# First loads of the mixing stage issued at the end of the attention stage, into buffers allocated from the other end of SBUF

A Trainium2 kernel in raw Bass, reviewed for correctness before it was run.

## The reference

~~~python
import numpy as np
import jax
import jax.numpy as jnp
def _softmax(x, axis=-1):
    return jax.nn.softmax(x, axis=axis)
def _gelu(x):
    return jax.nn.gelu(x, approximate=True)
def _silu(x):
    return jax.nn.silu(x)
def _sigmoid(x):
    return jax.nn.sigmoid(x)
def _layernorm(x, axis=-1, eps=1e-05):
    m = jnp.mean(x, axis=axis, keepdims=True)
    v = jnp.var(x, axis=axis, keepdims=True)
    return (x - m) / jnp.sqrt(v + eps)
def _scatter_add(tgt, idx, src, axis=0):
    return tgt.at[idx].add(src)
def _segment_sum(src, seg, n):
    return jax.ops.segment_sum(src, seg, n)
kernel_name = 'mk_flamingo_gated_d1_seqx_r4_e72141'
def setup_inputs(seed: int=0):
    np.random.seed(seed)
    _w = jnp.asarray
    def _rec_inputs():
        import jax
        import jax.numpy as jnp
        _rk = jax.random.key(seed)
        x = -0.0002928 + 1 * jax.random.normal(jax.random.fold_in(_rk, 1), (8, 512, 256), jnp.float32)
        _lenS = 512 - jax.random.randint(jax.random.fold_in(_rk, 7), (8,), 0, max(1, 512 // 4) + 1, jnp.int32)
        _lenS2 = 1601 - jax.random.randint(jax.random.fold_in(_rk, 8), (8,), 0, max(1, 1601 // 4) + 1, jnp.int32)
        _ctx_512P = jax.random.normal(jax.random.fold_in(_rk, 11), (8, 16, 128), jnp.float32)
        _ctx_512c = jax.random.dirichlet(jax.random.fold_in(_rk, 511), 0.3 * jnp.ones((16,), jnp.float32), (8, 1601))
        _ctx_512t = jnp.einsum('bsk,bkd->bsd', _ctx_512c, _ctx_512P)
        _ctx_512t = _ctx_512t * jax.lax.rsqrt(jnp.mean(jnp.square(_ctx_512t)) + 1e-12) * 0.953939
        ctx_512 = 0.00222621 + 0.99962 * (_ctx_512t + 0.3 * jax.random.normal(jax.random.fold_in(_rk, 611), (8, 1601, 128), jnp.float32))
        _g = jax.random.normal(jax.random.fold_in(_rk, 9001), (2, 1), jnp.float32)
        _g = jnp.sign(_g) * jnp.maximum(jnp.abs(_g), 1.0) + (_g == 0) * 1.0
        g_xattn = _g[0]
        g_ffn = _g[1]
        return (x, ctx_512, g_xattn, g_ffn)
    x, ctx_512, g_xattn, g_ffn = _rec_inputs()
    def _L0_xattn_setup():
        import jax, jax.numpy as jnp
        import numpy as np
        B, T, TC, C, CC, H = (2, 512, 128, 256, 128, 16)
        D = C // H
        def _heads(t):
            b, l, _ = t.shape
            return t.reshape(b, l, H, D).transpose(0, 2, 1, 3)
        key = jax.random.key(seed)
        ks = jax.random.split(key, 18)
        w = lambda k, i, o: jax.random.normal(k, (i, o), jnp.float32) / np.sqrt(i).astype(np.float32)
        return {'x': jax.random.normal(ks[0], (B, T, C), jnp.float32), 'cross_input': jax.random.normal(ks[1], (B, TC, CC), jnp.float32), 'Wk': w(ks[2], C, C), 'bk': jnp.zeros((C,), jnp.float32), 'Wq': w(ks[3], C, C), 'bq': jnp.zeros((C,), jnp.float32), 'Wv': w(ks[4], C, C), 'bv': jnp.zeros((C,), jnp.float32), 'Wck': w(ks[5], CC, C), 'bck': jnp.zeros((C,), jnp.float32), 'Wcq': w(ks[6], C, C), 'bcq': jnp.zeros((C,), jnp.float32), 'Wcv': w(ks[7], CC, C), 'bcv': jnp.zeros((C,), jnp.float32), 'Wp': w(ks[8], C, C), 'bp': jnp.zeros((C,), jnp.float32)}
    _L0_xattn_all = _L0_xattn_setup()
    _L0_xattn_in = {k: v for k, v in _L0_xattn_all.items() if k in ('Wk', 'bk', 'Wq', 'bq', 'Wv', 'bv', 'Wck', 'bck', 'Wcq', 'bcq', 'Wcv', 'bcv', 'Wp', 'bp')}
    del _L0_xattn_all
    def _L0_ffn_setup():
        import jax, jax.numpy as jnp
        import numpy as np
        H, I, E, NS, C = (256, 256, 6, 2, 2)
        TOPK = 2
        TEMP = 1.0
        EPS = 1e-06
        key = jax.random.key(seed)
        ks = jax.random.split(key, 20)
        sd = 0.02
        inp = {'x': jax.random.normal(ks[0], (4, 512, H), jnp.float32), 'router_W': jax.random.normal(ks[1], (C, H, E), jnp.float32) * sd, 'router_b': jax.random.normal(ks[2], (C, E), jnp.float32) * sd, 'gate_bias': jax.random.normal(ks[3], (C, E), jnp.float32) * sd, 'exp_Wup': jax.random.normal(ks[4], (E, H, I), jnp.float32) * sd, 'exp_bup': jnp.zeros((E, I), jnp.float32), 'exp_Wg': jax.random.normal(ks[5], (E, I, I), jnp.float32) * sd, 'exp_bg': jnp.zeros((E, I), jnp.float32), 'exp_Wdown': jax.random.normal(ks[6], (E, I, H), jnp.float32) * sd, 'exp_bdown': jnp.zeros((E, H), jnp.float32), 'share_Wup': jax.random.normal(ks[7], (H, NS * I), jnp.float32) * sd, 'share_bup': jnp.zeros((NS * I,), jnp.float32), 'share_Wg': jax.random.normal(ks[8], (I, I), jnp.float32) * sd, 'share_bg': jnp.zeros((I,), jnp.float32), 'share_Wdown': jax.random.normal(ks[9], (I, H), jnp.float32) * sd, 'share_bdown': jnp.zeros((H,), jnp.float32), 'norm_w': jnp.ones((C, H), jnp.float32)}
        return inp
    _L0_ffn_all = _L0_ffn_setup()
    _L0_ffn_in = {k: v for k, v in _L0_ffn_all.items() if k in ('router_W', 'router_b', 'gate_bias', 'exp_Wup', 'exp_bup', 'exp_Wg', 'exp_bg', 'exp_Wdown', 'exp_bdown', 'share_Wup', 'share_bup', 'share_Wg', 'share_bg', 'share_Wdown', 'share_bdown', 'norm_w')}
    del _L0_ffn_all
    return {'x': x, 'ctx_512': ctx_512, 'g_xattn': g_xattn, 'g_ffn': g_ffn, 'L0_xattn_Wk': _L0_xattn_in['Wk'], 'L0_xattn_bk': _L0_xattn_in['bk'], 'L0_xattn_Wq': _L0_xattn_in['Wq'], 'L0_xattn_bq': _L0_xattn_in['bq'], 'L0_xattn_Wv': _L0_xattn_in['Wv'], 'L0_xattn_bv': _L0_xattn_in['bv'], 'L0_xattn_Wck': _L0_xattn_in['Wck'], 'L0_xattn_bck': _L0_xattn_in['bck'], 'L0_xattn_Wcq': _L0_xattn_in['Wcq'], 'L0_xattn_bcq': _L0_xattn_in['bcq'], 'L0_xattn_Wcv': _L0_xattn_in['Wcv'], 'L0_xattn_bcv': _L0_xattn_in['bcv'], 'L0_xattn_Wp': _L0_xattn_in['Wp'], 'L0_xattn_bp': _L0_xattn_in['bp'], 'L0_ffn_router_W': _L0_ffn_in['router_W'], 'L0_ffn_router_b': _L0_ffn_in['router_b'], 'L0_ffn_gate_bias': _L0_ffn_in['gate_bias'], 'L0_ffn_exp_Wup': _L0_ffn_in['exp_Wup'], 'L0_ffn_exp_bup': _L0_ffn_in['exp_bup'], 'L0_ffn_exp_Wg': _L0_ffn_in['exp_Wg'], 'L0_ffn_exp_bg': _L0_ffn_in['exp_bg'], 'L0_ffn_exp_Wdown': _L0_ffn_in['exp_Wdown'], 'L0_ffn_exp_bdown': _L0_ffn_in['exp_bdown'], 'L0_ffn_share_Wup': _L0_ffn_in['share_Wup'], 'L0_ffn_share_bup': _L0_ffn_in['share_bup'], 'L0_ffn_share_Wg': _L0_ffn_in['share_Wg'], 'L0_ffn_share_bg': _L0_ffn_in['share_bg'], 'L0_ffn_share_Wdown': _L0_ffn_in['share_Wdown'], 'L0_ffn_share_bdown': _L0_ffn_in['share_bdown'], 'L0_ffn_norm_w': _L0_ffn_in['norm_w']}
def reference(x, ctx_512, g_xattn, g_ffn, L0_xattn_Wk, L0_xattn_bk, L0_xattn_Wq, L0_xattn_bq, L0_xattn_Wv, L0_xattn_bv, L0_xattn_Wck, L0_xattn_bck, L0_xattn_Wcq, L0_xattn_bcq, L0_xattn_Wcv, L0_xattn_bcv, L0_xattn_Wp, L0_xattn_bp, L0_ffn_router_W, L0_ffn_router_b, L0_ffn_gate_bias, L0_ffn_exp_Wup, L0_ffn_exp_bup, L0_ffn_exp_Wg, L0_ffn_exp_bg, L0_ffn_exp_Wdown, L0_ffn_exp_bdown, L0_ffn_share_Wup, L0_ffn_share_bup, L0_ffn_share_Wg, L0_ffn_share_bg, L0_ffn_share_Wdown, L0_ffn_share_bdown, L0_ffn_norm_w):
    import jax
    import jax.numpy as jnp
    def _L0_xattn_ref(x, cross_input, Wk, bk, Wq, bq, Wv, bv, Wck, bck, Wcq, bcq, Wcv, bcv, Wp, bp):
        import jax, jax.numpy as jnp
        import numpy as np
        B, T, TC, C, CC, H = (2, 512, 128, 256, 128, 16)
        D = C // H
        def _heads(t):
            b, l, _ = t.shape
            return t.reshape(b, l, H, D).transpose(0, 2, 1, 3)
        scale = np.float32(1.0 / np.sqrt(D))
        q = _heads(x @ Wq + bq)
        k = _heads(x @ Wk + bk)
        v = _heads(x @ Wv + bv)
        att = jnp.einsum('bhqd,bhkd->bhqk', q, k) * scale
        causal = jnp.tril(jnp.ones((T, T), bool))
        att = jnp.where(causal[None, None], att, -jnp.inf)
        y = jnp.einsum('bhqk,bhkd->bhqd', jax.nn.softmax(att, axis=-1), v)
        qc = _heads(x @ Wcq + bcq)
        kc = _heads(cross_input @ Wck + bck)
        vc = _heads(cross_input @ Wcv + bcv)
        attc = jnp.einsum('bhqd,bhkd->bhqk', qc, kc) * scale
        y = y + jnp.einsum('bhqk,bhkd->bhqd', jax.nn.softmax(attc, axis=-1), vc)
        y = y.transpose(0, 2, 1, 3).reshape(x.shape[0], T, C)
        return y @ Wp + bp
    def _L0_ffn_ref(x, router_W, router_b, gate_bias, exp_Wup, exp_bup, exp_Wg, exp_bg, exp_Wdown, exp_bdown, share_Wup, share_bup, share_Wg, share_bg, share_Wdown, share_bdown, norm_w):
        import jax, jax.numpy as jnp
        import numpy as np
        H, I, E, NS, C = (256, 256, 6, 2, 2)
        TOPK = 2
        TEMP = 1.0
        EPS = 1e-06
        B, S, Hd = x.shape
        xf = x.reshape(-1, Hd)
        for j in range(C):
            residual = xf
            gate = (xf @ router_W[j] + router_b[j]) / TEMP
            biased = gate + gate_bias[j]
            _, ids = jax.lax.top_k(biased, TOPK)
            sel = (ids[:, :, None] == jnp.arange(E)[None, None, :]).any(axis=1)
            weights = jax.nn.softmax(jnp.where(sel, gate, -jnp.inf), axis=-1)
            h = jnp.einsum('nh,ehi->eni', xf, exp_Wup) + exp_bup[:, None, :]
            h = jax.nn.silu(jnp.einsum('eni,eij->enj', h, exp_Wg) + exp_bg[:, None, :]) * h
            eo = jnp.einsum('eni,eih->enh', h, exp_Wdown) + exp_bdown[:, None, :]
            combined = jnp.einsum('ne,enh->nh', weights, eo)
            s = (xf @ share_Wup + share_bup).reshape(-1, NS, I)
            s = jax.nn.silu(s @ share_Wg + share_bg) * s
            share_out = (s @ share_Wdown + share_bdown).sum(axis=1)
            z = combined + share_out
            y = residual + z
            y = y * jax.lax.rsqrt(jnp.mean(y * y, axis=-1, keepdims=True) + EPS) * norm_w[j]
            xf = y
        return xf.reshape(B, S, Hd)
    x = x + jnp.tanh(g_xattn[0]) * _L0_xattn_ref(_layernorm(x, axis=-1), ctx_512, L0_xattn_Wk, L0_xattn_bk, L0_xattn_Wq, L0_xattn_bq, L0_xattn_Wv, L0_xattn_bv, L0_xattn_Wck, L0_xattn_bck, L0_xattn_Wcq, L0_xattn_bcq, L0_xattn_Wcv, L0_xattn_bcv, L0_xattn_Wp, L0_xattn_bp)
    x = x + jnp.tanh(g_ffn[0]) * _L0_ffn_ref(_layernorm(x, axis=-1), L0_ffn_router_W, L0_ffn_router_b, L0_ffn_gate_bias, L0_ffn_exp_Wup, L0_ffn_exp_bup, L0_ffn_exp_Wg, L0_ffn_exp_bg, L0_ffn_exp_Wdown, L0_ffn_exp_bdown, L0_ffn_share_Wup, L0_ffn_share_bup, L0_ffn_share_Wg, L0_ffn_share_bg, L0_ffn_share_Wdown, L0_ffn_share_bdown, L0_ffn_norm_w)
    return x
_drawn_inputs = setup_inputs
def setup_inputs(seed=0):
    import zlib
    import numpy as np
    out = dict(_drawn_inputs(seed))
    spreads = {'L0_xattn_bk': (0.0, 0.8),
     'L0_xattn_bq': (0.0, 0.453),
     'L0_xattn_bv': (0.0, 0.1),
     'L0_xattn_bck': (0.0, 0.8),
     'L0_xattn_bcq': (0.0, 0.334),
     'L0_xattn_bcv': (0.0, 0.1),
     'L0_xattn_bp': (0.0, 0.1),
     'L0_ffn_exp_bup': (0.0, 0.8),
     'L0_ffn_exp_bg': (0.0, 0.602),
     'L0_ffn_exp_bdown': (0.0, 0.1),
     'L0_ffn_share_bup': (0.0, 0.506),
     'L0_ffn_share_bg': (0.0, 0.289),
     'L0_ffn_share_bdown': (0.0, 0.1),
     'L0_ffn_norm_w': (1.0, 0.2)}
    factors = {'L0_ffn_exp_Wup': 3.325, 'L0_ffn_exp_Wg': 4.328, 'L0_ffn_exp_Wdown': 3.128}
    for name, (base, spread) in spreads.items():
        noise = np.random.default_rng([zlib.crc32(name.encode()), seed]).standard_normal(out[name].shape)
        drawn = base * np.exp(spread * noise) if base else spread * noise
        out[name] = jnp.asarray(drawn.astype(out[name].dtype))
    for name, factor in factors.items():
        out[name] = (out[name] * factor).astype(out[name].dtype)
    return out
~~~

## The kernel before

This version passed the check below.

Parts that the change does not touch are left out, as marked.

~~~python
from contextlib import ExitStack
import numpy as np
import concourse.bass as bass
import concourse.mybir as mybir
from concourse.alu_op_type import AluOpType as ALU
ACT = mybir.ActivationFunctionType
AX = mybir.AxisListType
F32, F32R, BF16 = mybir.dt.float32, mybir.dt.float32r, mybir.dt.bfloat16
P = 128
B, T, C = 8, 512, 256
H, D = 16, 16
TC, CC = 1601, 128
KC = C // P
QT = T // P
G = 4
NG = H // G
NI = B * NG
GC = G * D
NK = T + TC
CTXT = -(-TC // P)
NKT = QT + CTXT
LASTK = TC - (CTXT - 1) * P
TCE = TC + TC % 2
SCALE = 1.0 / float(np.sqrt(D))
NEG = -3.0e38
NE, NS, NL, IW = 6, 2, 2, 256
NX = NE + NS
LN_EPS, RMS_EPS = 1e-5, 1e-6
QPART = [0, 0, 1]
KPART = [0, 1, 0]
KROWS = D * len(QPART)
NKE = NK + NK % 2
def bcast(ap, n, axis):
    shape = list(ap.shape)
    shape[axis] = n
    return ap.to_broadcast(shape)
class Res:
    def __init__(self, nc, ctx, prefix):
        self.nc, self.ctx, self.prefix, self.spare, self.sems = nc, ctx, prefix, {}, []
    def sb(self, name, shape, dt=F32):
        return self.ctx.enter_context(self.nc.sbuf_tensor(self.prefix + name, shape, dt))
    def ps(self, name, shape, dt=F32):
        return self.ctx.enter_context(self.nc.psum_tensor(self.prefix + name, shape, dt))
    def sem(self, name):
        s = self.ctx.enter_context(self.nc.semaphore(self.prefix + name))
        self.sems.append(s)
        return s
    def prime(self, credit=()):
        extra = dict(credit)
        with self.nc.Block() as block:
            def share(k):
                def body(eng):
                    for s in self.sems[k::4]:
                        eng.sem_inc(s, 1 + extra.get(s.name, 0))
                return body
            for k, engine in enumerate((block.gpsimd, block.vector, block.scalar, block.sync)):
                engine(share(k))
    def carrier(self, eng):
        if id(eng) not in self.spare:
            self.spare[id(eng)] = self.sem(f"spare{len(self.spare)}")
        eng.sem_inc(self.spare[id(eng)], 1)
def mm3(pe, out, wH, wL, xH, xL, start, stop):
    pe.matmul(out, wL, xH, start=start, stop=False)
    pe.matmul(out, wH, xL, start=False, stop=False)
    return pe.matmul(out, wH, xH, start=False, stop=stop)
WRITES = ("q0", "q1", "k0", "k1", "c0", "c1", "v")
def written(tag, batches):
    return (64 if tag == "v" else 32) * batches + 1
class Constants:
    STEPS = 3 + 1 + 8
    def __init__(self, r_, a):
        self.a = a
        self.idf = r_.sb("idf", [P, P])
        self.idm, self.mqm = r_.sb("idm", [P, 2, P], BF16), r_.sb("mqm", [P, 2, P], BF16)
        self.tg, self.graw = r_.sb("tg", [P, 2]), r_.sb("graw", [P, 2])
        self.s_g, self.s_m = r_.sem("g"), r_.sem("m")
    def load(self, sp):
        for n, g in enumerate(("g_xattn", "g_ffn")):
            sp.dma_start(self.graw[:, n:n + 1], self.a[g].rearrange("(o c) -> o c", o=1).to_broadcast([P, 1])
                         ).then_inc(self.s_g, 16)
    def identity(self, pool):
        pool.memset(self.idf[:, :], 1.0).then_inc(self.s_m, 1)
        pool.wait_ge(self.s_m, 1)
        pool.affine_select(out=self.idf[:, :], in_=self.idf[:, :], compare_op=ALU.is_equal, fill=0.0, base=0,
# ... lines 85 to 102 left out
class First:
    def __init__(self, r_):
        self.K, self.Q = r_.sb("K0", [P, 2, NKE], F32R), r_.sb("Q0", [P, 2, 2, T], F32R)
        self.vraw = r_.sb("vraw0", [P, NKT, GC])
# ... lines 107 to 116 left out
    def load_zeros(self, eng):
# ... lines 118 to 120 left out
        for h in range(2):
            eng.dma_start(self.Q[64 * h + KROWS:64 * h + 64, :, :, :].bitcast(F32), self.zero[:, :, :, :]).then_inc(self.s_ld, 16)
    def load_rows(self, eng, h, r, QS, KS):
        rows = slice(64 * h + r * D, 64 * h + (r + 1) * D)
        eng.dma_start(self.K[rows, :, 0:NK].bitcast(F32),
                      KS[KPART[r]].rearrange("(i p h d) c -> i h d p c", i=NI, p=2, h=2)[0, h]).then_inc(self.s_ld, 16)
        q = QS[QPART[r]].rearrange("(i p h d) (k c) -> i h k d p c", i=NI, p=2, h=2, k=2)
        for kind in range(2):
            eng.dma_start(self.Q[rows, kind].bitcast(F32), q[0, h, kind]).then_inc(self.s_ld, 16)
    def load_values(self, eng, VS):
        eng.dma_start(self.vraw[:, :, :], VS[0]).then_inc(self.s_vld, 16)
def stage_project(nc, a, QS, KS, VS, const, first):
    with ExitStack() as ctx:
# ... lines 134 to 149 left out
        NBANK = 6
# ... lines 151 to 161 left out
        CH = [402, 400, 400, 400]
        outs = [("q", 0, 0, "q0"), ("q", 1, 0, "q0"), ("q", 0, 1, "q1"), ("q", 1, 1, "q1"),
                ("k", 2, 0, "k0"), ("k", 2, 1, "k1"), ("vs", 0), ("vs", 2)]
        NSELF = len(outs)
# ... lines 166 to 171 left out
        NO = len(outs)
# ... lines 173 to 175 left out
        NSP = len(split)
# ... lines 177 to 186 left out
        with nc.Block() as block:
            @block.sync
            def _(sp):
                sp.dma_start(xin[:, :, :], a["x"][0].rearrange("(t p) c -> p t c", p=P)).then_inc(s_x, 16)
                for n, w in enumerate(("Wq", "Wcq", "Wk", "Wv")):
                    sp.dma_start(wraw[:, n], a[w].rearrange("(k p) n -> p k n", p=P)).then_inc(s_w[min(n, 2)], 16)
                sp.dma_start(bcol[:, :, :], a["bcol"]).then_inc(s_bias, 16)
                sp.dma_start(ctxr[:, 0:TC], a["ctxT"][0]).then_inc(s_c, 16)
                for n, w in enumerate(("Wck", "Wcv")):
                    sp.dma_start(craw[:, n], a[w]).then_inc(s_w[2], 16)
                for n, w in enumerate(("bv", "bcv")):
                    sp.dma_start(bvrow[:, n], a[w].rearrange("(o c) -> o c", o=1).to_broadcast([P, C])).then_inc(s_bias, 16)
                const.load(sp)
                def write(b, tag):
# ... lines 201 to 211 left out
                def body(b, more, more2):
# ... lines 213 to 221 left out
                    for g in range(NG):
                        dst = VS.rearrange("(b g) p t c -> b g p t c", b=B)[bass.ds(b, 1), g]
                        sp.dma_start(dst.rearrange("o p t c -> (o p) t c"), vbuf[:, g]).then_inc(s_wr["v"], 16)
                load_x(1)
                with sp.Fori(0, B - 2) as b:
# ... lines 227 to 245 left out
            def _(dve):
                dve.wait_ge(s_cst, 4)
                def weight_low(n):
                    dve.wait_ge(s_wH, n + 2)
                    if n < 4:
                        dve.tensor_tensor(wL[:, n], wraw[:, n], wH[:, n].bitcast(F32), ALU.subtract).then_inc(s_wL, 1)
                    else:
                        dve.tensor_tensor(cL[:, n - 4], craw[:, n - 4], cH[:, n - 4].bitcast(F32), ALU.subtract).then_inc(s_wL, 1)
                def statistics(n):
                    dve.wait_ge(s_x, 16 * (n + 1) + 1)
# ... lines 256 to 323 left out
            def _(act):
                def weight_high(n):
                    act.wait_ge(s_w[min(n, 2)], 16 * (4 if n >= 2 else 1) + 1)
                    if n < 4:
                        act.activation(wH[:, n], wraw[:, n], ACT.Copy).then_inc(s_wH, 1)
                    else:
                        act.activation(cH[:, n - 4], craw[:, n - 4], ACT.Copy).then_inc(s_wH, 1)
                for n in range(2):
                    weight_high(n)
# ... lines 333 to 337 left out
                def ctx_high(n):
# ... lines 339 to 341 left out
                    act.activation(ctxH[:, :], ctxr[:, :], ACT.Copy).then_inc(s_ctxH, 1)
                def body(b, more, early=None):
                    seen = set()
                    for k, o in enumerate(outs):
# ... lines 346 to 374 left out
            def _(pe):
# ... lines 376 to 384 left out
                def body(b, more):
                    for k, o in enumerate(outs):
# ... lines 387 to 393 left out
                        if k in weight:
                            pe.wait_ge(s_wL, weight[k] + 2)
                        prev = k - NBANK if k >= NBANK else max(i for i in range(NO) if i % NBANK == k) - NO
                        pe.wait_ge(s_fin, NO * (b + 1) + prev + 2)
# ... lines 398 to 413 left out
                                      ctxL[:, at:at + n], True, True)
                        else:
                            for i in range(2):
                                tt = o[1] + i
                                if tt >= CTXT:
                                    continue
                                rows = LASTK if tt == CTXT - 1 else P
                                tok = slice(tt * P, tt * P + rows)
                                ins = mm3(pe, bank[0:rows, i * C:(i + 1) * C], ctxH[:, tok], ctxL[:, tok],
                                          cH[:, 1, :], cL[:, 1, :], True, True)
                        ins.then_inc(s_out, 1)
                transpose_x(0)
                with pe.Fori(0, B - 1) as b:
                    body(b, True)
                body(B - 1, False)
def stage_attend(nc, a, QS, KS, VS, YS, XS, XR, idf, idm, mqm, first):
    with ExitStack() as ctx:
        r_ = Res(nc, ctx, "at_")
        NU, NP, NB = 3, 3, 3
        K = [first.K] + [r_.sb(f"K{u}", [P, 2, NKE], F32R) for u in range(1, NU)]
        Q = [first.Q] + [r_.sb(f"Q{u}", [P, 2, 2, T], F32R) for u in range(1, NU)]
        vraw = [first.vraw, r_.sb("vraw1", [P, NKT, GC])]
        V = [r_.sb(f"V{u}", [P, NKT, G, 2 * D]) for u in range(2)]
        Pt = [r_.sb(f"P{u}", [P, G, T]) for u in range(NP)]
        zero, part, mx = first.zero, first.part, first.mx
        sh = [r_.sb(f"sh{k}", [G * QT, 2, P], F32R) for k in range(2)]
        O = [r_.sb(f"O{k}", [P, T]) for k in range(2)]
        den = r_.sb("den", [P, 2, QT, G])
        yk = [r_.sb(f"y{k}", [P, QT, G, D]) for k in range(2)]
        ysum = [r_.sb(f"ysum{u}", [P, QT, GC]) for u in range(2)]
        ST = [r_.ps(f"ST{i}", [P, T]) for i in range(NB)]
        R = [r_.ps(f"R{i}", [P, 2, T]) for i in range(2)]
        OP = r_.ps("OP", [P, T])
# ... lines 447 to 453 left out
        SELF, CROSS = 0, 1
        LAST = NKT - 1
        NST = NKT * G
        LOADS = 20
        XC = 402
        XOFF = [0, 400, 800, TC - XC]
        mtiles = [("x", p, q, c) for p in range(2) for q in range(QT) for c in range(4)]
        NMX = len(mtiles)
        mtiles += [("s", p, q) for p in range(2) for q in range(QT)]
        NM = len(mtiles)
# ... lines 464 to 516 left out
        with nc.Block() as block:
            @block.sync
            def _(sp):
                def load(n):
                    u = n % NU
                    if n >= NU:
# ... lines 523 to 536 left out
                def load_values(n):
                    if n >= 2:
                        sp.wait_ge(s_v, n - 1)
                    sp.dma_start(vraw[n % 2][:, :, :], VS[n]).then_inc(s_vld[n % 2], 16)
                def shift_rows(n, kind):
                    sp.wait_ge(s_drain, slot["SHIFT", n, kind] + 1)
# ... lines 543 to 547 left out
                def store(n):
                    sp.wait_ge(s_ya, n + 1)
                    sp.dma_start(YS[n // NG, :, :, n % NG * GC:(n % NG + 1) * GC], ysum[n % 2][:, :, :]).then_inc(s_yst[n % 2], 16)
                for n in WRITES:
                    sp.wait_ge(first.s_wr[n], written(n, B))
                load(1)
                load_values(1)
# ... lines 555 to 560 left out
                                         zero[:, :, :, :].rearrange("r k p c -> r (k p c)")).then_inc(s_xs, 16)
                for n in range(NI):
                    if n + 2 < NI:
                        load(n + 2)
                        load_values(n + 2)
                    clear(n)
                    if n % NG == 1:
                        b = n // NG
                        sp.dma_start(XR[:, b * QT:(b + 1) * QT, :], a["x"][b].rearrange("(t p) c -> p t c", p=P)
                                     ).then_inc(s_xr, 16)
                    shift_rows(n, SELF)
                    if n >= 1:
                        store(n - 1)
                    if n + 1 < NI:
                        shift_rows(n + 1, CROSS)
                store(NI - 1)
                for u in range(2):
                    sp.wait_ge(s_yst[u], 16 * (NI // 2))
                sp.wait_ge(s_xs, sum(16 * (dst.shape[0] // P) for dst in XS))
                sp.wait_ge(s_xr, 16 * B)
            @block.gpsimd
            def _(pool):
                for n in WRITES:
                    pool.wait_ge(first.s_wr[n], written(n, B))
                for u in range(2):
                    pool.memset(V[u][:, :, :, D:2 * D], 1.0).then_inc(s_one, 1)
                def ones(n):
                    for h in range(2):
                        pool.wait_ge(s_one, 2 * n + h)
                        pool.memset(K[n][64 * h + 32:64 * h + 64, :, :].bitcast(F32), 1.0).then_inc(s_one, 1)
                    pool.wait_ge(s_one, 2 * n + 2)
                def values(n):
                    if n == 0:
                        pool.wait_ge(first.s_vld, 16)
                    else:
                        pool.wait_ge(s_vld[n % 2], 16 * ((n + 1) // 2))
# ... lines 597 to 604 left out
                for n in range(NI):
# ... lines 606 to 614 left out
                    if n >= 2:
                        pool.wait_ge(s_yst[n % 2], 16 * (n // 2))
                    pool.tensor_tensor(ysum[n % 2][:, :, :].rearrange("p t c -> p (t c)"),
                                       yk[0][:, :, :, :].rearrange("p t h d -> p (t h d)"),
                                       yk[1][:, :, :, :].rearrange("p t h d -> p (t h d)"), ALU.add).then_inc(s_ya, 1)
            @block.vector
            def _(dve):
# ... lines 622 to 633 left out
                def shift_parts(n, kind, k, buf):
                    t, out = buf[0:G * QT, 0, 0:P], sh[kind]
                    if n == 0 and kind == CROSS:
                        for w in WRITES:
                            dve.wait_ge(first.s_wr[w], written(w, B))
                    if n >= 1:
                        dve.wait_ge(s_shd[kind], 64 * n)
# ... lines 641 to 681 left out
            def _(pe):
# ... lines 683 to 731 left out
                for e in events:
# ... lines 733 to 743 left out
                    if e[0] == "MAX":
                        if e[2] == 0:
                            if n == 0:
                                pe.wait_ge(first.s_ld, 16 * LOADS)
                            else:
                                pe.wait_ge(s_ld[n % NU], 16 * LOADS * (n // NU + (n % NU > 0)))
                        ins = max_tile(n, e[2], buf)
                    elif e[0] == "SHIFT":
                        if e[2] == CROSS:
                            pe.wait_ge(s_pm, n + 1)
                        else:
                            pe.wait_ge(s_drain, slot["MAX", n, NM - 1] + 1)
                        ins = pe.transpose(buf[0:G * QT, 0, 0:P], mx[:, e[2]].rearrange("p h r q -> p (h r q)"), idf[:, :])
                    else:
                        pe.wait_ge(s_oe, 2 * n + (1 if e[2] == CROSS else 2))
                        for q in range(QT):
                            ins = pe.transpose(buf[:, 0, q * P:(q + 1) * P], O[e[2]][:, q * P:(q + 1) * P], idf[:, :])
                    ins.then_inc(s_fill, 1)
class Router:
    def __init__(self, r_):
        self.NRO, self.NRP = 20, 15
        self.HB, self.HT = B // 2, B * QT // 2
        self.NBK = 2 * self.HT + NE - 1
        HT, NBK = self.HT, self.NBK
        self.rw = r_.sb("rw", [P, NL, KC, 2 * NE], F32R)
        self.rbias, self.gbias = r_.sb("rbias", [P, NL, NE]), r_.sb("gbias", [P, NL, NE])
        self.prio = r_.sb("prio", [P, HT, NE])
        self.gt, self.bi, self.eq, self.tm = (r_.sb("g_" + n, [P, HT, NE]) for n in ("gt", "bi", "eq", "tm"))
        self.s12 = r_.sb("s12", [P, 2, HT, NE])
        self.mx, self.v12 = r_.sb("mx", [P, HT, 1]), r_.sb("v12", [P, 2, HT])
        self.dd, self.th = r_.sb("dd", [P, HT]), r_.sb("th", [P, HT])
        self.Mb = r_.sb("Mb", [P, HT, NE], BF16)
        self.tri, self.ones = r_.sb("tri", [P, P], BF16), r_.sb("ones", [P, P], BF16)
        self.LT, self.lt6 = r_.sb("LT", [P, NE, NE]), r_.sb("lt6", [P, NE, NE])
# ... lines 778 to 801 left out
    def ranks(self, pe, bank):
        HT = self.HT
# ... lines 804 to 808 left out
        ins.then_inc(self.s_rk, 1)
    def scatter(self, pool, r, t, j, XS, XR):
        h = r % 2
        if t == 0 and j == 0:
            pool.wait_ge(self.s_gate, self.gate(r, self.NRO + 10))
        pool.indirect_dma_start(XS[h], bass.IndirectOffsetOnAxis(ap=self.IDX[h][:, j, t:t + 1], axis=0),
                                XR[:, h * self.HT + t, :], None).then_inc(self.s_sc[h][t // QT], 16)
    def tanh(self, act, r):
        act.wait_ge(self.s_gate, self.gate(r, self.NRO))
# ... lines 818 to 881 left out
        elif i == 9:
            ins = dve.tensor_copy(self.IDX[h][:, :, :], self.pos[:, :, :])
        elif i == 10:
            ins = dve.tensor_tensor(self.bcmp[:, :, :], self.blk[0:1, :].rearrange("p (b o) -> p b o", o=1
                                                                                  ).to_broadcast([1, NBK, NE - 1]),
                                    row(first[0:1, 1:NE], NBK), ALU.is_ge)
        elif i == 11:
            ins = dve.tensor_reduce(self.bexp[:, :], self.bcmp[:, :, :], AX.X, ALU.add)
        elif i == 12:
            ins = dve.tensor_copy(self.BT[h][:, :], self.bexp[:, :])
        else:
            if i == 13:
                dve.wait_ge(self.s_th, r + 1)
            ins = dve.tensor_scalar(self.WTS[h][:, i - 13], self.th[:, :], 0.5 if i == 13 else -0.5, 0.5, ALU.mult, ALU.add)
        ins.then_inc(s_gate, 1)
def stage_mix(nc, a, YS, X1S, XS, XR, w, BR, SEL, R, tg, idf):
    with ExitStack() as ctx:
        r_ = Res(nc, ctx, "mx_")
        wraw, wH, wL = r_.sb("wraw", [P, KC, C]), r_.sb("wH", [P, KC, C], F32R), r_.sb("wL", [P, KC, C], F32R)
        bp = r_.sb("bp", [P, C])
        y = [r_.sb(f"y{u}", [P, QT, C]) for u in range(2)]
        x1 = [r_.sb(f"x1{u}", [P, QT, C]) for u in range(2)]
        yH, yL = ([r_.sb(f"{n}{u}", [P, KC, T], F32R) for u in range(2)] for n in ("yH", "yL"))
        xH, xL = (r_.sb(n, [P, KC, T], F32R) for n in ("xH", "xL"))
        st6, st2 = ([r_.sb(f"{n}{u}", [P, QT, m]) for u in range(2)] for n, m in (("st6", 6), ("st2", 2)))
        var, rstd, nmr = ([r_.sb(f"{n}{u}", [P, QT]) for u in range(2)] for n in ("var", "rstd", "nmr"))
        expo = r_.sb("expo", [P, QT])
        rraw = r_.sb("rraw", [P, NL, KC, NE])
        upT, up, wg, wd = ([r_.sb(f"{n}{u}", [P, KC, IW]) for u in range(2)] for n in ("upT", "up", "wg", "wd"))
        bg = r_.sb("bg", [P, NX, KC])
        NB3 = BR.shape[0]
        raw, bcx = r_.sb("raw", [NB3, 3, C]), r_.sb("bcx", [P, KC, NB3])
        tp = r_.ps("tp", [P, KC, T])
        op = r_.ps("op", [P, QT, C])
        comb, bias, xt = r_.ps("comb", [P, KC, IW]), r_.ps("bias", [P, KC]), r_.ps("xt", [P, T])
        s_w, s_wH, s_wL, s_b, s_r, s_rw, s_bp, s_e, s_pool = (
            r_.sem(n) for n in ("w", "wH", "wL", "b", "r", "rw", "bp", "e", "pool"))
        s_y, s_f, s_so = ([r_.sem(f"{n}{u}") for u in range(2)] for n in ("y", "f", "so"))
        s_xb, s_T, s_yH, s_yL, s_op, s_x1, s_st, s_ag, s_var, s_rs, s_nm, s_xf = (
            r_.sem(n) for n in ("xb", "T", "yH", "yL", "op", "x1", "st", "ag", "var", "rs", "nm", "xf"))
        s_c, s_bi, s_fH, s_fL, s_cH, s_cL, s_bo = (r_.sem(n) for n in ("c", "bi", "fH", "fL", "cH", "cL", "bo"))
        s_raw, s_rows, s_bc, s_br = (r_.sem(n) for n in ("raw", "rows", "bc", "br"))
        s_t, s_xH, s_xL = (r_.sem(n) for n in ("t", "xH", "xL"))
        NSC = R.HT // 2
        events = []
        for s in range(B + 2):
            ev = [("A", s), ("F", s)] if s < B else []
            ev += [("O", s - 1)] if 0 <= s - 1 < B else []
            ev += [("T", s - 2, 0)] if 0 <= s - 2 < B else []
            ev += [("FB", s)] if s < B else []
            ev += [("T", s - 2, 1), ("G", s - 2)] if 0 <= s - 2 < B else []
            ev += [("X", s - 1)] if 0 <= s - 1 < B else []
            ev += [("BC",)] if s == B else []
# ... lines 935 to 943 left out
            share = -(-len(steps) // len(ev))
            if s == R.HB + 3:
                share = 3
            for e in ev:
                events.append(e)
                events += steps[:share]
                steps = steps[share:]
        with nc.Block() as block:
            @block.sync
            def _(sp):
                def load_y(b):
                    if b >= 2:
                        sp.wait_ge(s_T, b - 1)
                    sp.dma_start(y[b % 2][:, :, :], YS[b]).then_inc(s_y[b % 2], 16)
                def load_weights(e):
                    if e >= 2:
                        sp.wait_ge(s_bo, e - 1)
                        sp.wait_ge(s_fL, e - 1)
                    for dst, src in ((upT, "WupT"), (wg, "Wg"), (up, "Wup"), (wd, "Wd")):
                        sp.dma_start(dst[e % 2][:, :, :], a[src][e].rearrange("(k p) n -> p k n", p=P)).then_inc(s_f[e % 2], 16)
                load_y(0)
                sp.dma_start(wraw[:, :, :], a["Wp"].rearrange("(k p) n -> p k n", p=P)).then_inc(s_w, 16)
                sp.dma_start(bp[:, :], a["bp"].rearrange("(o c) -> o c", o=1).to_broadcast([P, C])).then_inc(s_w, 16)
                sp.dma_start(bg[:, :, :], a["bg"]).then_inc(s_b, 16)
                sp.dma_start(w["bu"][:, :, :], a["bup"]).then_inc(s_b, 16)
                load_weights(0)
                load_y(1)
                load_weights(1)
                sp.dma_start(rraw[:, :, :, :], a["router_W"]).then_inc(s_r, 16)
                for j in range(NL):
                    for dst, src in ((R.rbias, "router_b"), (R.gbias, "gate_bias")):
                        sp.dma_start(dst[:, j], a[src][j:j + 1, :].to_broadcast([P, NE])).then_inc(s_r, 16)
                sp.wait_ge(s_raw, 1)
                for row in range(0, NB3, 32):
                    sp.dma_start(raw[row:row + NE, 1, :], a["bur"]).then_inc(s_rows, 16)
                    sp.dma_start(raw[row:row + NE + 1, 2, :], a["bd"]).then_inc(s_rows, 16)
                for s in range(B + 1):
                    if s + 2 < B:
                        load_y(s + 2)
                    if s >= 1:
                        sp.wait_ge(s_x1, 2 * s)
                        sp.dma_start(X1S[s - 1], x1[(s - 1) % 2][:, :, :]).then_inc(s_so[(s - 1) % 2], 16)
                    if s + 2 < B:
                        load_weights(s + 2)
                for u in range(2):
                    sp.wait_ge(s_so[u], 16 * (B // 2))
            @block.gpsimd
            def _(pool):
                pool.memset(raw[:, :, :], 0.0).then_inc(s_raw, 1)
                pool.wait_ge(s_raw, 1)
                pool.memset(bcx[:, :, :], 0.0).then_inc(s_raw, 1)
                pool.memset(expo[:, :], -0.5).then_inc(s_e, 1)
                pool.wait_ge(s_bp, 1)
                def add_bias(b):
                    rows = XR[:, QT * b:QT * (b + 1), :]
# ... lines 999 to 1001 left out
                add_bias(1)
                pool.memset(R.tri[:, :], 1.0).then_inc(s_pool, 1)
                pool.memset(R.ones[:, :], 1.0).then_inc(s_pool, 1)
                pool.memset(R.LT[:, :, :], 0.0).then_inc(s_pool, 1)
                pool.iota(R.blk[:, :], pattern=[[P, R.NBK]], base=0, channel_multiplier=0,
                          allow_small_or_imprecise_dtypes=True).then_inc(s_pool, 1)
                pool.wait_ge(s_pool, 4)
                pool.affine_select(out=R.tri[:, :], in_=R.tri[:, :], compare_op=ALU.is_ge, fill=0.0, base=-1,
                                   pattern=[[1, P]], channel_multiplier=-1).then_inc(s_pool, 1)
                for e in range(1, NE):
                    pool.memset(R.LT[:, e, 0:e], float(P)).then_inc(s_pool, 1)
                for e in range(NE):
                    pool.memset(R.prio[:, :, e:e + 1], float(NE - e)).then_inc(s_pool, 1)
                pool.memset(SEL[:, :, :], 1.0).then_inc(s_pool, 1)
                done = 6 + NE - 1 + NE
                for h in range(NB3 // 32):
                    pool.wait_ge(s_pool, done + h)
                    rows = SEL[32 * h:32 * h + 32, :, :]
                    pool.affine_select(out=rows, in_=rows, compare_op=ALU.is_equal, fill=0.0, base=0,
                                       pattern=[[-1, NE + 1], [0, P]], channel_multiplier=1).then_inc(s_pool, 1)
                pool.wait_ge(s_pool, done + NB3 // 32)
                two = SEL[:, NE, :]
                pool.tensor_scalar(two, two, float(NS), None, ALU.mult).then_inc(s_pool, 1)
                pool.wait_ge(s_pool, done + NB3 // 32 + 1)
                for e in events:
                    if e[0] == "O":
# ... lines 1028 to 1036 left out
            def _(dve):
                dve.wait_ge(s_wH, 1)
                dve.tensor_tensor(wL[:, :, :], wraw[:, :, :], wH[:, :, :].bitcast(F32), ALU.subtract).then_inc(s_wL, 1)
                for e in events:
                    if e[0] == "A":
# ... lines 1042 to 1046 left out
                    elif e[0] == "F":
# ... lines 1048 to 1051 left out
                        if x <= NE:
                            ins = dve.tensor_tensor(w["dL"][:, x], wd[x % 2][:, :, :], w["dH"][:, x].bitcast(F32), ALU.subtract)
                        ins.then_inc(s_fL, 1)
                    elif e[0] == "O":
                        b = e[1]
                        dve.wait_ge(s_xb, b + 1)
                        if b >= 2:
                            dve.wait_ge(s_so[b % 2], 16 * (b // 2))
                            dve.wait_ge(s_xf, QT * (b - 1))
                        for i in range(2):
# ... lines 1062 to 1075 left out
                    elif e[0] == "T":
                        n = KC * e[1] + e[2]
                        if n == 0:
                            dve.wait_ge(s_rw, 1)
                            dve.tensor_tensor(R.rw[:, :, :, NE:2 * NE], rraw[:, :, :, :], R.rw[:, :, :, 0:NE].bitcast(F32),
                                              ALU.subtract).then_inc(s_rw, 1)
                        dve.wait_ge(s_xH, n + 1)
                        dve.tensor_tensor(xL[:, e[2], :], xt[:, :], xH[:, e[2], :].bitcast(F32), ALU.subtract).then_inc(s_xL, 1)
                    elif e[0] == "FB":
                        x = e[1]
                        if x == 0:
                            dve.wait_ge(s_b, 32)
                        dve.wait_ge(s_cH, x + 1)
                        dve.tensor_tensor(w["WL"][:, x, :, 0], comb[:, :, :], w["WH"][:, x, :, 0].bitcast(F32), ALU.subtract
                                          ).then_inc(s_cL, 1)
                        dve.wait_ge(s_bi, x + 1)
                        dve.tensor_tensor(w["bc"][:, x, :], bias[:, :], bg[:, x, :], ALU.add).then_inc(s_bo, 1)
                    elif e[0] == "X":
                        b = e[1]
# ... lines 1095 to 1097 left out
                    elif e[0] == "BC":
                        dve.wait_ge(s_raw, 2)
                        dve.wait_ge(s_bo, NX)
                        for m in range(KC):
                            for row in range(0, NB3, 32):
# ... lines 1103 to 1105 left out
                        for n in range(1, 3):
                            for h in range(n, 3):
                                rows = slice(32 * h, 32 * h + 32)
                                whole = raw[rows, :, :].rearrange("p r c -> p (r c)")
                                dve.tensor_tensor(whole, whole, BR[rows, :], ALU.subtract).then_inc(s_br, 1)
                                dve.wait_ge(s_br, done + 1)
                                dve.tensor_copy(BR[rows, :], whole).then_inc(s_br, 1)
                                done += 2
                                dve.wait_ge(s_br, done)
                    elif e[0] == "RO":
                        if e[2] == 0:
                            dve.wait_ge(s_pool, 5 + NE - 1 + NE)
                            dve.wait_ge(s_r, 16 * (1 + 2 * NL))
                        R.choose(dve, e[1], e[2])
                    elif e[0] == "RP":
                        R.positions(dve, e[1], e[2], xt)
            @block.scalar
            def _(act):
                act.wait_ge(s_w, 32)
                act.activation(bp[:, :], bp[:, :], ACT.Copy, scale=tg[:, 0:1]).then_inc(s_bp, 1)
                act.activation(wH[:, :, :], wraw[:, :, :], ACT.Copy).then_inc(s_wH, 1)
                for e in events:
                    if e[0] == "A":
# ... lines 1129 to 1134 left out
                    elif e[0] == "F":
                        x = e[1]
                        act.wait_ge(s_f[x % 2], 64 * (x // 2 + 1))
                        ins = act.activation(w["WH"][:, x, :, 1], up[x % 2][:, :, :], ACT.Copy)
                        if x <= NE:
# ... lines 1140 to 1151 left out
                    elif e[0] == "X":
                        b = e[1]
                        act.wait_ge(s_nm, b + 1)
                        if b == 0:
                            act.wait_ge(s_r, 16 * (1 + 2 * NL))
                            act.activation(R.rw[:, :, :, 0:NE], rraw[:, :, :, :], ACT.Copy).then_inc(s_rw, 1)
                        for t in range(QT):
                            act.activation(XR[:, QT * b + t, :], x1[b % 2][:, t, :], ACT.Identity, bias=nmr[b % 2][:, t:t + 1],
# ... lines 1160 to 1245 left out
def stage_experts(nc, a, XR, X1S, XS, RS, w, BR, SEL, R, tg, out, idf):
    with ExitStack() as ctx:
        r_ = Res(nc, ctx, "ex_")
        TT, NHF, HB = B * QT, 2, B // 2
        HT = TT // NHF
        NBK = 2 * HT + NE - 1
        NR = NL * NHF
        NK_ = NR * NBK
# ... lines 1254 to 1265 left out
        NGB = 4
# ... lines 1267 to 1272 left out
        NBANK = 7
        bank = [r_.ps(f"bank{i}", [P, T]) for i in range(NBANK)]
        passes, events, extra = [], [], {}
        NRO, NRP = R.NRO, R.NRP
# ... lines 1277 to 1756 left out
def build(nc, a, out):
    QS = nc.dram_tensor("q_parts", [2, NI * GC, 2 * T], F32).ap()
    KS = nc.dram_tensor("k_parts", [2, NI * GC, NK], F32).ap()
    VS = nc.dram_tensor("v_items", [NI, P, NKT, GC], F32).ap()
    YS = nc.dram_tensor("y_rows", [B, P, QT, C], F32).ap()
    X1S = nc.dram_tensor("x1_blocks", [B, P, QT, C], F32).ap()
    HT = B * QT // 2
    XS = [nc.dram_tensor(f"sorted{h}", [(2 * HT + NE - 1) * P, C], F32).ap() for h in range(2)]
    RS = [nc.dram_tensor(f"expert_rows{h}", [(2 * HT + NE - 1) * P, C], F32).ap() for h in range(2)]
    ZS = nc.dram_tensor("shared_rows", [2, HT, P, C], F32).ap()
    with ExitStack() as ctx:
        r_ = Res(nc, ctx, "c_")
        const = Constants(r_, a)
        idf, idm, mqm, tg = const.idf, const.idm, const.mqm, const.tg
        XR = r_.sb("XR", [P, B * QT, C])
        with ExitStack() as held:
            first = First(Res(nc, held, "f_"))
            stage_project(nc, a, QS, KS, VS, const, first)
            stage_attend(nc, a, QS, KS, VS, YS, XS, XR, idf, idm, mqm, first)
        w = {n: r_.sb(n, [P, NX, KC, 2, IW], F32R) for n in ("WH", "WL")}
        w.update({n: r_.sb(n, [P, NE + 1, KC, C], F32R) for n in ("dH", "dL")})
        w.update(bu=r_.sb("bu", [P, NX, KC]), bc=r_.sb("bc", [P, NX, KC]))
        BR, SEL = r_.sb("BR", [96, 3 * C], BF16), r_.sb("SEL", [96, NE + 1, P], BF16)
        R = Router(r_)
        stage_mix(nc, a, YS, X1S, XS, XR, w, BR, SEL, R, tg, idf)
        stage_experts(nc, a, XR, X1S, XS, RS, w, BR, SEL, R, tg, out, idf)
def lay_out(i):
    f = lambda n: np.ascontiguousarray(np.asarray(i[n], np.float32))
    att, ffn = (lambda n: f("L0_xattn_" + n)), (lambda n: f("L0_ffn_" + n))
    up = np.concatenate([ffn("exp_Wup"), ffn("share_Wup").reshape(C, NS, IW).transpose(1, 0, 2)])
    shared = lambda e, s: np.concatenate([ffn(e)] + [ffn(s)[None]] * NS)
    cols = lambda v: v.reshape(*v.shape[:-1], KC, P)
    bup = np.concatenate([ffn("exp_bup"), ffn("share_bup").reshape(NS, IW)])
    d = {n: att(n) for n in ("Wk", "Wq", "Wv", "bv", "Wck", "Wcq", "Wcv", "bcv", "Wp", "bp")}
    d["bcol"] = cols(np.stack([att(n) for n in ("bq", "bcq", "bk", "bck")])).transpose(2, 0, 1)
    d.update(x=f("x"), ctxT=f("ctx_512").transpose(0, 2, 1), g_xattn=f("g_xattn"), g_ffn=f("g_ffn"),
             Wup=up, WupT=up.transpose(0, 2, 1), Wg=shared("exp_Wg", "share_Wg"), Wd=shared("exp_Wdown", "share_Wdown"),
             bup=cols(bup).transpose(2, 0, 1), bg=cols(shared("exp_bg", "share_bg")).transpose(2, 0, 1),
             bur=ffn("exp_bup"), bd=np.concatenate([ffn("exp_bdown"), ffn("share_bdown")[None]]),
             router_W=ffn("router_W").reshape(NL, KC, P, NE).transpose(2, 0, 1, 3), router_b=ffn("router_b"), gate_bias=ffn("gate_bias"), norm_w=ffn("norm_w"))
    return {n: np.ascontiguousarray(v) for n, v in d.items()}
def kernel(**inputs):
# ... lines 1799 to 1802 left out
    aps = {n: nc.dram_tensor("in_" + n, v.shape, mybir.dt.from_np(v.dtype), kind="ExternalInput").ap()
           for n, v in arrays.items()}
    out = nc.dram_tensor("out", (B, T, C), F32, kind="ExternalOutput").ap()
# ... lines 1806 to 1809 left out
~~~

## The change

The mixing stage used to begin with a burst of DMAs for the output-projection weights, the first attention rows, the first two experts' weights and the router weights, and its engines waited for them. This version puts those buffers and their semaphores into a class `Early`. They are allocated on the right side of SBUF before the attention stage and kept until the mixing stage is over. The sync engine issues the loads in the attention stage's last trip, once batch 0 of `YS` has been stored, so they overlap the tail of attention. The mixing stage then issues only the remaining loads and waits on the same semaphores.

~~~diff
--- before.py
+++ after.py
@@ -38,8 +38,10 @@
     def __init__(self, nc, ctx, prefix):
         self.nc, self.ctx, self.prefix, self.spare, self.sems = nc, ctx, prefix, {}, []
     def sb(self, name, shape, dt=F32):
         return self.ctx.enter_context(self.nc.sbuf_tensor(self.prefix + name, shape, dt))
+    def sb_top(self, name, shape, dt=F32):
+        return self.ctx.enter_context(self.nc.sbuf_tensor(self.prefix + name, shape, dt, side="right"))
     def ps(self, name, shape, dt=F32):
         return self.ctx.enter_context(self.nc.psum_tensor(self.prefix + name, shape, dt))
     def sem(self, name):
         s = self.ctx.enter_context(self.nc.semaphore(self.prefix + name))
@@ -425,9 +427,9 @@
                 transpose_x(0)
                 with pe.Fori(0, B - 1) as b:
                     body(b, True)
                 body(B - 1, False)
-def stage_attend(nc, a, QS, KS, VS, YS, XS, XR, idf, idm, mqm, first):
+def stage_attend(nc, a, QS, KS, VS, YS, XS, XR, idf, idm, mqm, first, early):
     with ExitStack() as ctx:
         r_ = Res(nc, ctx, "at_")
         NU, NP, NB = 3, 3, 3
         K = [first.K] + [r_.sb(f"K{u}", [P, 2, NKE], F32R) for u in range(1, NU)]
@@ -572,8 +574,12 @@
                     if n >= 1:
                         store(n - 1)
                     if n + 1 < NI:
                         shift_rows(n + 1, CROSS)
+                    else:
+                        for u in range(2):
+                            sp.wait_ge(s_yst[u], 16 * (NG // 2))
+                        early.load(sp, a, YS)
                 store(NI - 1)
                 for u in range(2):
                     sp.wait_ge(s_yst[u], 16 * (NI // 2))
                 sp.wait_ge(s_xs, sum(16 * (dst.shape[0] // P) for dst in XS))
@@ -758,8 +764,27 @@
                         pe.wait_ge(s_oe, 2 * n + (1 if e[2] == CROSS else 2))
                         for q in range(QT):
                             ins = pe.transpose(buf[:, 0, q * P:(q + 1) * P], O[e[2]][:, q * P:(q + 1) * P], idf[:, :])
                     ins.then_inc(s_fill, 1)
+class Early:
+    def __init__(self, r_):
+        self.wraw, self.bp = r_.sb_top("wraw", [P, KC, C]), r_.sb_top("bp", [P, C])
+        self.bg, self.rraw = r_.sb_top("bg", [P, NX, KC]), r_.sb_top("rraw", [P, NL, KC, NE])
+        self.y = r_.sb_top("y0", [P, QT, C])
+        self.expert = {n: [r_.sb_top(f"{n}{u}", [P, KC, IW]) for u in range(2)] for n in ("upT", "wg", "up", "wd")}
+        self.s_y, self.s_w, self.s_b, self.s_r = (r_.sem(n) for n in ("y0", "w", "b", "r"))
+        self.s_f = [r_.sem(f"f{u}") for u in range(2)]
+    def load_expert(self, sp, a, e):
+        for n, src in (("upT", "WupT"), ("wg", "Wg"), ("up", "Wup"), ("wd", "Wd")):
+            sp.dma_start(self.expert[n][e % 2][:, :, :], a[src][e].rearrange("(k p) n -> p k n", p=P)).then_inc(self.s_f[e % 2], 16)
+    def load(self, sp, a, YS):
+        sp.dma_start(self.y[:, :, :], YS[0]).then_inc(self.s_y, 16)
+        sp.dma_start(self.wraw[:, :, :], a["Wp"].rearrange("(k p) n -> p k n", p=P)).then_inc(self.s_w, 16)
+        sp.dma_start(self.bp[:, :], a["bp"].rearrange("(o c) -> o c", o=1).to_broadcast([P, C])).then_inc(self.s_w, 16)
+        sp.dma_start(self.bg[:, :, :], a["bg"]).then_inc(self.s_b, 16)
+        for e in range(2):
+            self.load_expert(sp, a, e)
+        sp.dma_start(self.rraw[:, :, :, :], a["router_W"]).then_inc(self.s_r, 16)
 class Router:
     def __init__(self, r_):
         self.NRO, self.NRP = 20, 15
         self.HB, self.HT = B // 2, B * QT // 2
@@ -893,31 +918,29 @@
             if i == 13:
                 dve.wait_ge(self.s_th, r + 1)
             ins = dve.tensor_scalar(self.WTS[h][:, i - 13], self.th[:, :], 0.5 if i == 13 else -0.5, 0.5, ALU.mult, ALU.add)
         ins.then_inc(s_gate, 1)
-def stage_mix(nc, a, YS, X1S, XS, XR, w, BR, SEL, R, tg, idf):
+def stage_mix(nc, a, YS, X1S, XS, XR, w, BR, SEL, R, tg, idf, early):
     with ExitStack() as ctx:
         r_ = Res(nc, ctx, "mx_")
-        wraw, wH, wL = r_.sb("wraw", [P, KC, C]), r_.sb("wH", [P, KC, C], F32R), r_.sb("wL", [P, KC, C], F32R)
-        bp = r_.sb("bp", [P, C])
-        y = [r_.sb(f"y{u}", [P, QT, C]) for u in range(2)]
+        wraw, bp, bg, rraw = early.wraw, early.bp, early.bg, early.rraw
+        wH, wL = r_.sb("wH", [P, KC, C], F32R), r_.sb("wL", [P, KC, C], F32R)
+        y = [early.y, r_.sb("y1", [P, QT, C])]
         x1 = [r_.sb(f"x1{u}", [P, QT, C]) for u in range(2)]
         yH, yL = ([r_.sb(f"{n}{u}", [P, KC, T], F32R) for u in range(2)] for n in ("yH", "yL"))
         xH, xL = (r_.sb(n, [P, KC, T], F32R) for n in ("xH", "xL"))
         st6, st2 = ([r_.sb(f"{n}{u}", [P, QT, m]) for u in range(2)] for n, m in (("st6", 6), ("st2", 2)))
         var, rstd, nmr = ([r_.sb(f"{n}{u}", [P, QT]) for u in range(2)] for n in ("var", "rstd", "nmr"))
         expo = r_.sb("expo", [P, QT])
-        rraw = r_.sb("rraw", [P, NL, KC, NE])
-        upT, up, wg, wd = ([r_.sb(f"{n}{u}", [P, KC, IW]) for u in range(2)] for n in ("upT", "up", "wg", "wd"))
-        bg = r_.sb("bg", [P, NX, KC])
+        upT, up, wg, wd = (early.expert[n] for n in ("upT", "up", "wg", "wd"))
         NB3 = BR.shape[0]
         raw, bcx = r_.sb("raw", [NB3, 3, C]), r_.sb("bcx", [P, KC, NB3])
         tp = r_.ps("tp", [P, KC, T])
         op = r_.ps("op", [P, QT, C])
         comb, bias, xt = r_.ps("comb", [P, KC, IW]), r_.ps("bias", [P, KC]), r_.ps("xt", [P, T])
-        s_w, s_wH, s_wL, s_b, s_r, s_rw, s_bp, s_e, s_pool = (
-            r_.sem(n) for n in ("w", "wH", "wL", "b", "r", "rw", "bp", "e", "pool"))
-        s_y, s_f, s_so = ([r_.sem(f"{n}{u}") for u in range(2)] for n in ("y", "f", "so"))
+        s_wH, s_wL, s_rw, s_bp, s_e, s_pool = (r_.sem(n) for n in ("wH", "wL", "rw", "bp", "e", "pool"))
+        s_w, s_b, s_r, s_f, s_y = early.s_w, early.s_b, early.s_r, early.s_f, [early.s_y, r_.sem("y1")]
+        s_so = [r_.sem(f"so{u}") for u in range(2)]
         s_xb, s_T, s_yH, s_yL, s_op, s_x1, s_st, s_ag, s_var, s_rs, s_nm, s_xf = (
             r_.sem(n) for n in ("xb", "T", "yH", "yL", "op", "x1", "st", "ag", "var", "rs", "nm", "xf"))
         s_c, s_bi, s_fH, s_fL, s_cH, s_cL, s_bo = (r_.sem(n) for n in ("c", "bi", "fH", "fL", "cH", "cL", "bo"))
         s_raw, s_rows, s_bc, s_br = (r_.sem(n) for n in ("raw", "rows", "bc", "br"))
@@ -955,22 +978,13 @@
                     if b >= 2:
                         sp.wait_ge(s_T, b - 1)
                     sp.dma_start(y[b % 2][:, :, :], YS[b]).then_inc(s_y[b % 2], 16)
                 def load_weights(e):
-                    if e >= 2:
-                        sp.wait_ge(s_bo, e - 1)
-                        sp.wait_ge(s_fL, e - 1)
-                    for dst, src in ((upT, "WupT"), (wg, "Wg"), (up, "Wup"), (wd, "Wd")):
-                        sp.dma_start(dst[e % 2][:, :, :], a[src][e].rearrange("(k p) n -> p k n", p=P)).then_inc(s_f[e % 2], 16)
-                load_y(0)
-                sp.dma_start(wraw[:, :, :], a["Wp"].rearrange("(k p) n -> p k n", p=P)).then_inc(s_w, 16)
-                sp.dma_start(bp[:, :], a["bp"].rearrange("(o c) -> o c", o=1).to_broadcast([P, C])).then_inc(s_w, 16)
-                sp.dma_start(bg[:, :, :], a["bg"]).then_inc(s_b, 16)
+                    sp.wait_ge(s_bo, e - 1)
+                    sp.wait_ge(s_fL, e - 1)
+                    early.load_expert(sp, a, e)
+                load_y(1)
                 sp.dma_start(w["bu"][:, :, :], a["bup"]).then_inc(s_b, 16)
-                load_weights(0)
-                load_y(1)
-                load_weights(1)
-                sp.dma_start(rraw[:, :, :, :], a["router_W"]).then_inc(s_r, 16)
                 for j in range(NL):
                     for dst, src in ((R.rbias, "router_b"), (R.gbias, "gate_bias")):
                         sp.dma_start(dst[:, j], a[src][j:j + 1, :].to_broadcast([P, NE])).then_inc(s_r, 16)
                 sp.wait_ge(s_raw, 1)
@@ -1768,18 +1782,21 @@
         r_ = Res(nc, ctx, "c_")
         const = Constants(r_, a)
         idf, idm, mqm, tg = const.idf, const.idm, const.mqm, const.tg
         XR = r_.sb("XR", [P, B * QT, C])
+        tail = ctx.enter_context(ExitStack())
         with ExitStack() as held:
             first = First(Res(nc, held, "f_"))
             stage_project(nc, a, QS, KS, VS, const, first)
-            stage_attend(nc, a, QS, KS, VS, YS, XS, XR, idf, idm, mqm, first)
+            early = Early(Res(nc, tail, "ea_"))
+            stage_attend(nc, a, QS, KS, VS, YS, XS, XR, idf, idm, mqm, first, early)
         w = {n: r_.sb(n, [P, NX, KC, 2, IW], F32R) for n in ("WH", "WL")}
         w.update({n: r_.sb(n, [P, NE + 1, KC, C], F32R) for n in ("dH", "dL")})
         w.update(bu=r_.sb("bu", [P, NX, KC]), bc=r_.sb("bc", [P, NX, KC]))
         BR, SEL = r_.sb("BR", [96, 3 * C], BF16), r_.sb("SEL", [96, NE + 1, P], BF16)
         R = Router(r_)
-        stage_mix(nc, a, YS, X1S, XS, XR, w, BR, SEL, R, tg, idf)
+        stage_mix(nc, a, YS, X1S, XS, XR, w, BR, SEL, R, tg, idf, early)
+        tail.close()
         stage_experts(nc, a, XR, X1S, XS, RS, w, BR, SEL, R, tg, out, idf)
 def lay_out(i):
     f = lambda n: np.ascontiguousarray(np.asarray(i[n], np.float32))
     att, ffn = (lambda n: f("L0_xattn_" + n)), (lambda n: f("L0_ffn_" + n))
~~~

## The check

The check is the build for the chip, then a run in the instruction-level simulator with its race detector on. The run must end, and the outputs must be finite and agree with the reference within bounds. The ways it can end:

A. it passes
B. a data race: two accesses to the same memory (SBUF, PSUM or DRAM) that nothing orders, a PSUM bank conflict among them
C. a semaphore race: a wait that different increments can meet, or an increment or clear that is not ordered with a wait and can change what the wait sees
D. deadlock or hang: instructions wait on each other for ever, whether the build finds the cycle, the simulator stops, or the run times out
E. NaN or inf turns up in an output or on the way
F. wrong values: finite, but they differ from the reference by more than the check allows
G. a read of memory that was never written or still holds another tile's data, or an access out of bounds
H. the build refuses the kernel: no space, an operand or instruction that the hardware rules do not allow, or a check of the builder such as low-precision accumulation
I. the chip stops the program with an error

## The review, before the run

**Read of `YS[0]` while attention still stores.** This is the only new DRAM dependency. Batch 0 is written by `store(0..3)`: items 0 and 2 on `s_yst[0]`, items 1 and 3 on `s_yst[1]`. SP waits for `16 * (NG // 2)` = 32 on both.

A later store must not help reach 32. Before item 4 rewrites `ysum[0]`, the pool engine runs `pool.wait_ge(s_yst[n % 2], 16 * (n // 2))`, which is 32. `store(4)` needs `s_ya >= 5`, which follows that wait. Item 5 does the same for `s_yst[1]`. At most one store per semaphore is in flight, so 32 means exactly the right two. Stores still in flight go to `YS[7]`, which is disjoint.

**Early buffers against earlier owners of those bytes.** The project stage's last stores may outlive its block. SP waits for every tag in `WRITES` at the top of the attention block, long before `early.load`. Engine accesses end with the block, as the attention buffers already rely on.

**Space in attention.** Bytes per partition:
- Constants and `XR` take about 34.3 K.
- Three `K` take 50.7 K and three `Q` take 24.6 K.
- `vraw` takes 8.7 K, `V` 17.4 K and `Pt` 24.6 K.
- `zero` takes 8.2 K, and the rest about 10.8 K.

That is roughly 180 K. `Early` adds 2048 + 1024 + 64 + 96 + 4096 + 8·2048 = 23,712, giving about 204 K. The Trainium skill's SBUF page gives about 208 KiB usable, which is 212,992. The old mixing stage already totals about 207 K by the same count, so that budget holds here. The mixing total is unchanged because the same tensors only moved.

**Lifetimes.** `held` closes while `Early` is live, so the release order is no longer globally nested. The SBUF tensors are on opposite sides, and each side still unwinds last-in first-out. The semaphores are interleaved, which is safe provided they come from a free pool. `tail.close()` comes after the mixing block, and by then every early DMA has been waited for.

**Counts in the mixing stage.**
- `s_w`: two early DMAs, `act.wait_ge(s_w, 32)`. Safe.
- `s_b`: `bg` early and `bu` in the mixing stage, wait 32. Safe.
- `s_r`: `rraw` early plus four router loads is 80 = `16 * (1 + 2 * NL)`. Safe.
- `s_f[u]`: 64 from each early expert, then experts 2 to 7 add 64 each. ACT waits `64 * (x // 2 + 1)`, ending at 256 on both. Safe.
- `s_y[0]`: 16 early, then `load_y(2)`, `load_y(4)` and `load_y(6)` behind `s_T`. `load_y(1)` is still issued in the mixing stage. Safe.
- The shown mixing waits carry no +1, and the early semaphores are not primed, so the values agree.

**Reuse in flight.** `load_weights` lost its `if e >= 2`, but its only remaining call is `load_weights(s + 2)`. The `s_bo` and `s_fL` guards therefore still protect each rewrite. `load_y` keeps its `s_T` guard.

**Loads crossing the block boundary.** They are not waited for at the end of attention. Their semaphores live in `tail`, and consumers wait on them. `first.s_ld` and `first.s_vld` already cross a boundary this way.

**Deadlock.** In the last trip the new waits follow `store(NI - 2)`, whose own wait implies the value 32 was reached long before. `store(NI - 1)` follows the loads, and nothing in attention waits on them.

**Shapes, names, numerics.** The DMA patterns are the old ones. A tensor and a semaphore both named `y0` existed before too. No arithmetic changes.

**Least trust.** The allocator is the weakest point: `side="right"`, the roughly 9 K left in attention beside declarations not shown, and the semaphores released out of nesting order.

Chances: A 84%, B 4%, C 3%, D 1%, E 0.5%, F 1%, G 1%, H 5%, I 0.5%.
Forecast: A

## The result

The version passed the check. It also gave the right result on a Trainium2 chip.

## Which parts matter

Each of these was run through the same check:

- the change without its part at lines 909 to 919 (from `rraw = r_.sb("rraw", [P, NL, KC, NE])`) of the kernel before: was refused by the build ("AssertionError: ran out of SBUF while allocating tensor mx_up1 (dt.float32[128, 2, 256]); need 2048B, have 1376B (base=204256, top=205632) /   line 1799, in build: stage_mix(nc, a, YS, X1S, XS, XR, w, BR, SEL, R, tg, idf, early) /   line 935, in stage_mix: upT, up, wg, wd = ([r_.sb(f"{n}{u}", [P, KC, IW]) for u in range(2)] for n in ("upT", "up", "wg", "wd"))")

## Why

**The buffers fit because they moved instead of being duplicated.** One run decides this. With lines 909 to 919 of the old kernel left as they were, the build stopped at `mx_up1` with `need 2048B, have 1376B (base=204256, top=205632)`.

`Early` takes 23,712 bytes per partition, and 205,632 + 23,712 = 229,344. That is 32 bytes short of 224 KiB, a gap that padding could explain. The right side therefore appears to start at the end of the 224 KiB that the Trainium skill's SBUF page gives as active. The message does not say where the left side starts. The left-side tensors on the lines shown come to about 183.8 K before `mx_up1`, about 20 K below `base`. The 16 KiB of DMA scratch that the page takes off, placed at the low end, and the declarations not shown would account for that, so the message does not contradict the page's figure of about 208 KiB usable.

The same message gives the slack of the passing version. Taking out the refused variant's `rraw` (96 bytes) and its three expert buffers (6,144) puts the end of the left side at about address 198,016. Adding `raw` (3,072) and `bcx` (768) gives about 201,856, against a top of 205,632. Roughly 3.8 K remain on the lines shown, so even two more 2,048-byte buffers would not have fitted.

**The early read of `YS[0]` follows its four stores.**
- SP waits for `16 * (NG // 2)`, which is 32, on both `s_yst` semaphores before `early.load(sp, a, YS)`.
- Items 0 and 2 raise the first semaphore, and items 1 and 3 raise the second.
- A later store cannot supply that count. The pool engine's `pool.wait_ge(s_yst[n % 2], 16 * (n // 2))` asks for 32 before items 4 and 5 write `ysum`, and `store(4)` and `store(5)` wait on `s_ya` behind that.
- Issuing the loads near the start of attention without these waits would read rows not yet stored (not run).

**The new waits cannot block.** In the last trip they come after `store(NI - 1 - 1)`, that is `store(30)`. That store waits for `s_ya` to reach 31, and the pool engine got there only after seeing 32 on both semaphores.

**The destination bytes are free.** SP starts attention with `sp.wait_ge(first.s_wr[n], written(n, B))` for every tag. The project stage's last output DMAs have therefore landed before anything is written at the right end.

**Counts span both stages.**
- `s_w` gets 32, all early.
- `s_b` gets 16 early and 16 from `bu`.
- `s_r` gets 16 early and 64 later, which is `16 * (1 + 2 * NL)`.
- `s_f[u]` gets 64 early and 64 for each later expert of that parity.
- `s_y[0]` gets its first 16 early, and `load_y(0)` is gone.

These semaphores are not primed, and the mixing waits shown carry no extra 1. A leftover `load_y(0)` would have put 32 on `s_y[0]` when only batch 0 was present, so the wait for batch 2 could pass too soon (not run).

**Reuse keeps its guards.** The unconditional waits in `load_weights` suit its only remaining call, `load_weights(s + 2)`.

**Lifetimes.** `Early` outlives `held`. Allocation from the right leaves the left side free to unwind under it, and `tail.close()` returns the space before `stage_experts`.

The evidence does not settle whether a left-side `Early`, a missing `tail.close()` or missing `s_yst` waits would have failed. It also does not show whether the kernel became faster.

## On a chip

The version also gave the right result on a Trainium2 chip, so its correctness there rests on that reported run and not on the simulator alone. One right run does not show every DMA timing. For those the argument rests on waits for the full total of every DMA that can be in flight on a semaphore or, for SP's new waits on `s_yst`, on the later stores having been issued only behind the pool engine's waits for 32; the skill's DMA page says that an intermediate value does not tell which bytes have landed, and that two DMAs in flight on one semaphore can fill each other's count.

## The review in hindsight

The forecast was right. The step that decided it was showing that 32 on each `s_yst` can come only from batch 0's stores, because the pool engine waits for 32 before `ysum` is rewritten. The tally of counts split across the two stages closed the other main risk. The review also named the allocator as the weakest point, and the refused variant failed in the allocator, though through duplicates in the mixing stage.

The space argument had a gap. It took about 208 KiB as the limit, which the tool message does not contradict, and added "The old mixing stage already totals about 207 K by the same count, so that budget holds here." A sum over only the visible declarations is a lower bound. The old stage's sum shows that at least that much fits, but attention's own 204 K could be too low by the declarations not shown, as the review said under least trust.

The tool message's addresses put the mixing stage at about 225.6 K, left and right together, about 3.8 K short of 224 KiB. If 16 KiB at the low end is reserved, that is about 209.2 K of tensors against about 208 KiB (212.8 K), close to the review's count of about 207 K. For the mixing stage the conclusion rested on the tensors having only moved, which the review did say.

## What to carry to other kernels

When loads are hoisted into an earlier stage, check that each moved buffer is no longer allocated in the old stage: here the duplicate allocations alone made the build refuse the kernel. Re-add every semaphore's increments across both stages, and find the wait that orders each early read after the store that produces its data. Treat a byte count over partial declarations as a lower bound. Read the base and top in an allocator message as addresses, and check whether they include a reserve before taking a usable size from them.
